# A change to a kernel

A Trainium2 kernel in Tile. Each change is traced through the code before it is run; then its result is given, and at the end why.

## The inputs

The reference program's inputs, by name, type and shape:

~~~text
x: float32 [4, 256, 256]
ctx_768: float32 [4, 4096, 192]
mask_BxS2_bf1: bool [4, 4096]
mask_BxS_bf1: bool [4, 256]
L0_xattn_Wq: float32 [256, 256]
L0_xattn_Wk: float32 [192, 256]
L0_xattn_Wv: float32 [192, 256]
L0_xattn_Wo: float32 [256, 256]
L0_attn_Wq: float32 [256, 512]
L0_attn_Wk: float32 [256, 512]
L0_attn_Wv: float32 [256, 512]
L0_attn_Wo: float32 [512, 256]
L0_ffn_gate_W: float32 [8, 256]
L0_ffn_gate_b: float32 [8]
L0_ffn_wi_W: float32 [1024, 256]
L0_ffn_wi_b: float32 [1024]
L0_ffn_wo_W: float32 [256, 1024]
L0_ffn_wo_b: float32 [256]
L0_ffn_lora_A: float32 [8, 4, 256]
L0_ffn_lora_B: float32 [8, 1024, 4]
L1_xattn_Wq: float32 [256, 128]
L1_xattn_Wk: float32 [192, 128]
L1_xattn_Wv: float32 [192, 256]
L1_xattn_W_film_in: float32 [256, 512]
L1_xattn_b_film_in: float32 [512]
L1_xattn_W_film_out: float32 [256, 512]
L1_xattn_b_film_out: float32 [512]
L1_xattn_g_norm_in: float32 [256]
L1_xattn_b_norm_in: float32 [256]
L1_xattn_g_norm_out: float32 [256]
L1_xattn_b_norm_out: float32 [256]
L1_xattn_g_ffn: float32 [256]
L1_xattn_b_ffn: float32 [256]
L1_xattn_W1: float32 [256, 1024]
L1_xattn_b1: float32 [1024]
L1_xattn_W2: float32 [1024, 256]
L1_xattn_b2: float32 [256]
L1_xattn_log_dt: float32 [256]
L1_xattn_A_re: float32 [256, 64]
L1_xattn_A_im: float32 [256, 64]
L1_xattn_C_re: float32 [256, 64]
L1_xattn_C_im: float32 [256, 64]
L1_xattn_D_skip: float32 [256]
L1_xattn_mod_gate: float32 []
L1_attn_Wq: float32 [256, 256]
L1_attn_bq: float32 [256]
L1_attn_Wk: float32 [256, 256]
L1_attn_bk: float32 [256]
L1_attn_Wv: float32 [256, 256]
L1_attn_bv: float32 [256]
L1_attn_Wp: float32 [256, 256]
L1_attn_bp: float32 [256]
L1_ffn_weight: float32 [256, 256]
L1_ffn_bias: float32 [256]
L1_ffn_delta_w: float32 [256, 8]
L1_ffn_delta_act: float32 [1]
~~~

## The kernel

This version passes the check below. Parts that the changes do not touch are left out, as marked.

~~~python
import math
from contextlib import ExitStack
from functools import partial
import numpy as np
import concourse.bass as bass
import concourse.tile as tile
from concourse import mybir
from concourse.masks import make_identity
F32 = mybir.dt.float32
BF16 = mybir.dt.bfloat16
I32 = mybir.dt.int32
U32 = mybir.dt.uint32
U8 = mybir.dt.uint8
AF = mybir.ActivationFunctionType
ALU = mybir.AluOpType
AX = mybir.AxisListType
PSUM = bass.MemoryType.PSUM
P = 128
B, S, D = 4, 256, 256
NB = B * 2
G, DC = 4096, 192
GT = G // P
# ... lines 23 to 66 left out
def layernorm(c, pool, out, src, n=NB):
# ... lines 68 to 78 left out
def to_channels(c, psum, out, src, n=NB, gain=None, bias=None):
    nc = c.nc
    for k in range(2):
        for i0 in range(0, n, 4):
            m = min(4, n - i0)
            ps = psum.tile([P, 512], F32, tag="mm", name="ps_t")
            for i in range(m):
                nc.tensor.transpose(ps[:, i * P : (i + 1) * P], src[:, i0 + i, k * P : (k + 1) * P], c.ident)
            dst = out[:, k, i0 * P : (i0 + m) * P]
            if gain is not None:
                nc.vector.tensor_scalar(dst, ps[:, : m * P], gain[:, k : k + 1], bias[:, k : k + 1], ALU.mult, ALU.add)
# ... lines 90 to 93 left out
def normed_channels(c, pool, psum):
    xnT = pool.tile([P, 2, B * S], F32, tag="xnT", name="xnT")
    with c.tc.tile_pool(name="norm", bufs=1) as tmp:
        xn = tmp.tile([P, NB, D], F32, tag="xn", name="xn")
# ... lines 98 to 109 left out
def add_projected(c, psum, b, ons, wo, bias=None):
    nc = c.nc
    n = len(ons)
    for tt in range(2):
# ... lines 114 to 120 left out
        if bias is not None:
            nc.gpsimd.tensor_tensor(xi, xi, bias, ALU.add)
def l0_xattn_weights(c, pool):
    w = Ctx()
    w.wk = load_kk(c, pool, "x0_wk", c.nc.scalar)
    w.mu = pool.tile([64, S], U8, tag="mu", name="mu")
# ... lines 127 to 131 left out
def mask_rows(c, pool, mu):
    nc = c.nc
    mf = pool.tile([64, S], F32, tag="mf", name="mf")
    nc.vector.tensor_scalar(mf, mu, 1.0, BIG, ALU.subtract, ALU.mult)
# ... lines 136 to 139 left out
def context_keys(c, pool, b, c4, queue=None):
    t = pool.tile([P, 1536], F32, tag="ctxT", name="ctxT")
    (queue or c.nc.sync).dma_start(t, c.a["ctxT"][b, c4])
    return t
def load_kk(c, pool, name, queue=None):
# ... lines 145 to 148 left out
    for i in range(2):
        queue.dma_start(t[64 * i : 64 * i + 64, 1, :], c.a[name][P:DC, :])
    return t
def l0_xattn(c, w):
# ... lines 153 to 155 left out
    with ExitStack() as es:
        one = es.enter_context(tc.tile_pool(name="x0_one", bufs=1))
        ring = es.enter_context(tc.tile_pool(name="x0_ring", bufs=7, space=PSUM))
        acc = es.enter_context(tc.tile_pool(name="x0_acc", bufs=1, space=PSUM))
        two = es.enter_context(tc.tile_pool(name="x0_two", bufs=2))
# ... lines 161 to 163 left out
        for i in range(2):
            kt = one.tile([P, 2, G], F32, tag=f"kt{i}", name=f"kt{i}")
            kts.append(kt)
            v = one.tile([P, GT * 8 * W + 16], F32, tag=f"v{i}", name=f"v{i}")
            vs.append(v)
            m = one.tile([P, 2, P], F32, tag=f"mexp{i}", name=f"mexp{i}")
            mexps.append(m)
# ... lines 171 to 175 left out
        def keys(b, gp):
            gs = slice(gp * P, (gp + 1) * P)
            for c4 in range(4):
                ctxT = context_keys(c, two, b, c4, nc.scalar if (b, gp) == (0, 0) else nc.sync)
                pss = [bank("ps_k0"), bank("ps_k1")]
                for j, ps in enumerate(pss):
                    nc.tensor.matmul(ps, w.wk[:, 0, gs], ctxT[:, j * 512 : (j + 1) * 512], start=True, stop=False)
                for j, ps in enumerate(pss):
                    hs = slice(64 * j, 64 * j + 64)
                    nc.tensor.matmul(ps, w.wk[hs, 1, gs], ctxT[hs, 1024:1536], start=False, stop=True)
                ks = two.tile([P, 2, 512], F32, tag="ks", name="ks")
                for j, ps in enumerate(pss):
                    nc.scalar.copy(ks[:, j, :], ps)
                for i in range(2):
                    for h in range(4):
                        r = 64 * i + 16 * h
                        nc.sync.dma_start(
                            kts[gp][32 * h : 32 * h + 16, i, c4 * 1024 : (c4 + 1) * 1024],
                            ks[r : r + 16].rearrange("p j n -> p (j n)"),
                        )
                yield
        def values(b, gp):
            v = vs[gp]
            gs = slice(gp * P, (gp + 1) * P)
            for c4 in range(4):
                ctxT = context_keys(c, two, b, c4)
                pss = [bank("ps_v0"), bank("ps_v1")]
                for i in range(4):
                    ks = slice(i * P, (i + 1) * P)
                    for j, ps in enumerate(pss):
                        k0 = j * 512 + i * P
                        nc.tensor.matmul(ps[:, ks], ctxT[:, k0 : k0 + P], w.wv[:, 0, gs], start=True, stop=False)
                    for j, ps in enumerate(pss):
# ... lines 209 to 216 left out
                for j, ps in enumerate(pss):
                    n0 = (8 * c4 + 4 * j) * 8
                    o = v[:, n0 * W : (n0 + 32) * W].rearrange("p (n d) -> p n d", d=W)
                    nc.scalar.copy(o[:, :, 0:16], ps.rearrange("p (n d) -> p n d", d=16))
                yield
# ... lines 222 to 224 left out
        for v, m in zip(vs, mexps):
# ... lines 226 to 231 left out
        def queries(u):
            b, g = divmod(u, 4)
            ps = bank("ps_q")
            for k in range(2):
                nc.tensor.matmul(
                    ps[:, :S],
                    w.wq[:, k, g * P : (g + 1) * P],
                    xnT[:, k, b * S : (b + 1) * S],
                    start=(k == 0),
                    stop=(k == 1),
                )
            q = two.tile([P, S], F32, tag="qa", name="qa")
            nc.vector.tensor_scalar(q, ps[:, :S], 0.25, c.cols[:, 3:4], ALU.mult, ALU.add)
            qas[u] = q
            mxs[u] = two.tile([P, 2, 4, 8], F32, tag="mx", name="mx")
        def with_largest(u):
            mexp = mexps[u % 2]
            nc.vector.tensor_reduce(
                mexp.rearrange("p t (h r) -> p t h r", r=32)[:, :, :, 16], mxs.pop(u), AX.X, ALU.max, negate=True
# ... lines 251 to 255 left out
            nc.vector.tensor_tensor(qb, ps[:, :S], qas.pop(u), ALU.add)
            qbs[u] = qb
        o_pss, late = {}, []
        def sums(k):
            if not late:
                return
            u, n, ew = late.pop(0)
# ... lines 263 to 277 left out
        def finish(u):
            b, g = divmod(u, 4)
            on = one.tile([P, S], F32, tag=f"on{g}", name=f"on{g}")
            attn_finish(c, two, ring, o_pss.pop(u)[:, :S], on)
            ons.append(on)
# ... lines 283 to 285 left out
        def step(s, a):
            ew = {}
            for hp in range(2):
# ... lines 289 to 320 left out
                if s:
                    weigh(1)
                    for h, ps in ts.items():
                        e = two.tile([P, 2, S], F32, tag=f"e{h}", name=f"e{h}")
                        nc.scalar.activation(e, ps.rearrange("p (k n) -> p k n", k=2), AF.Exp)
                        ew[h] = e
                if a:
                    for h, ps in ta.items():
                        nc.vector.tensor_reduce(mxs[u][:, tt, h, ch : ch + 1], ps, AX.X, ALU.max)
                sums(hp)
            if s:
                late.extend((s[0], 2 * s[1] + k, ew) for k in range(2))
        n = 16 * 16
        projections = {}
        for u in range(14):
            nb, ngp = divmod(u // 2 + 1, 2)
            projections[u] = (keys, values)[u % 2](nb, ngp), nb, ngp
        first_keys, first_values = keys(0, 0), values(0, 0)
        queries(0)
        for t in range(-LEAD, n):
            if t < 0:
                i = t + LEAD
                if i < 16 and i % 4 == 0:
                    next(first_keys, None)
                if i % 4 == 2 or i == 17:
                    next(first_values, None)
            u, kp = divmod(t, 16)
            ua, ka = divmod(t + LEAD, 16)
            if ua < 16 and ka == 0 and ua > 0:
                queries(ua)
# ... lines 351 to 353 left out
            if u in projections:
# ... lines 355 to 357 left out
                if kp % 3 == 0:
                    next(steps, None)
        for _ in range(2):
            sums(0)
def ctx_channels(c, psum, out, cx):
    nc = c.nc
    ps = psum.tile([P, 512], F32, tag="mm", name="ps_c0")
    for i in range(4):
        nc.tensor.transpose(ps[:, i * P : (i + 1) * P], cx[:, i, 0:P], c.ident)
    nc.vector.tensor_copy(out[:, 0, :], ps)
    ps = psum.tile([P, 512], F32, tag="mm", name="ps_c1")
    for i in range(4):
        nc.tensor.transpose(ps[0:64, i * P : (i + 1) * P], cx[:, i, P:DC], c.ident)
# ... lines 371 to 379 left out
def l0_attn(c, w, beside):
    nc, tc = c.nc, c.tc
    with ExitStack() as es:
        big = es.enter_context(tc.tile_pool(name="a0_big", bufs=3, space=PSUM))
        psum = es.enter_context(tc.tile_pool(name="a0_ps", bufs=2, space=PSUM))
        two = es.enter_context(tc.tile_pool(name="a0_two", bufs=2))
        def bank(name):
            return psum.tile([P, 512], F32, tag="mm", name=name)
        def tokens(b):
            xn = two.tile([P, 2, D], F32, tag="xn", name="xn")
            layernorm(c, two, xn, c.x[:, 2 * b : 2 * b + 2, :], n=2)
            xnT = two.tile([P, 2, S], F32, tag="xnT", name="xnT")
            ps = bank("ps_t")
            for k in range(2):
                for i in range(2):
                    nc.tensor.transpose(
                        ps[:, k * S + i * P : k * S + (i + 1) * P], xn[:, i, k * P : (k + 1) * P], c.ident
                    )
            nc.vector.tensor_copy(xnT.rearrange("p k n -> p (k n)"), ps)
            vn = two.tile([P, 2, 512], F32, tag="vn", name="vn")
            for tt in range(2):
                ps = bank("ps_v")
                for k in range(2):
                    nc.tensor.matmul(
                        ps, xnT[:, k, tt * P : (tt + 1) * P], w.wv[:, k, :], start=(k == 0), stop=(k == 1)
                    )
                nc.scalar.copy(vn[:, tt, :], ps)
            return xnT, vn
        def queries_keys(xnT, g):
            ps = bank("ps_qk")
            for i, wt in enumerate((w.wq, w.wk)):
# ... lines 411 to 428 left out
        def masked_scores(lhs, rhs, which, name):
            s = two.tile([P, 4, S + P], F32, tag=name, name=name)
            pss = [big.tile([P, 2, 512], F32, tag="big", name="ps_s") for _ in range(2)]
# ... lines 432 to 442 left out
            for j, ps in enumerate(pss):
                nc.vector.tensor_tensor(s[:, 2 * j : 2 * j + 2, :], ps[:, :, 0 : S + P], m, ALU.mult)
            return s
        def summed(terms, name, scale=None):
            ps = bank("ps_" + name)
            n = len(terms)
            for tt in range(2):
                for j, (values, scores) in enumerate(terms):
                    for h in range(4):
                        hs = slice(32 * h, 32 * h + 32)
                        nc.tensor.matmul(
                            ps[hs, tt * P : S],
                            values[:, tt, hs],
                            scores[:, h, tt * S : S + tt * P],
# ... lines 457 to 465 left out
        def first_half(u):
            b, g = divmod(u, 4)
            if g == 0:
                rows[b] = tokens(b)
# ... lines 470 to 482 left out
        late = first_half(0)
        oTs = []
        for u in range(16):
            nxt = first_half(u + 1) if u + 1 < 16 else None
            for _ in range(2):
                next(beside, None)
            oTs.append(second_half(u, *late))
            late = nxt
# ... lines 491 to 493 left out
        for _ in beside:
            pass
# ... lines 496 to 506 left out
def l0_ffn(c, w):
    nc, tc = c.nc, c.tc
    with ExitStack() as es:
        one = es.enter_context(tc.tile_pool(name="f0_one", bufs=1))
        psum = es.enter_context(tc.tile_pool(name="f0_ps", bufs=4, space=PSUM))
        xnT = normed_channels(c, one, psum)
        two = es.enter_context(tc.tile_pool(name="f0_two", bufs=2))
        ps = psum.tile([P, NB, 40], F32, tag="mm", name="ps_g")
        for i in range(NB):
# ... lines 516 to 519 left out
        logits = one.tile([P, NB, 8], F32, tag="logits", name="logits")
        nc.vector.tensor_tensor(logits, ps[:, :, 0:8], w.bg.unsqueeze(1).to_broadcast([P, NB, 8]), ALU.add)
        low = one.tile([P, NB, 32], F32, tag="low", name="low")
        nc.scalar.copy(low, ps[:, :, 8:40])
        top = one.tile([P, NB, 8], F32, tag="top", name="top")
        idx = one.tile([P, NB, 8], U32, tag="idx", name="idx")
        for i in range(NB):
            nc.vector.max(top[:, i, :], logits[:, i, :])
            nc.vector.max_index(idx[:, i, :], top[:, i, :], logits[:, i, :])
        first = one.tile([P, NB], F32, tag="first", name="first")
        nc.vector.tensor_copy(first, idx[:, :, 0])
        hot = one.tile([P, NB, 8], F32, tag="hot", name="hot")
        nc.vector.tensor_tensor(
            hot,
            w.iota.unsqueeze(1).to_broadcast([P, NB, 8]),
            first.unsqueeze(2).to_broadcast([P, NB, 8]),
            ALU.is_equal,
        )
        kept = one.tile([P, NB, 32], F32, tag="kept", name="kept")
        nc.vector.tensor_tensor(
            kept.rearrange("p n (e r) -> p (n e) r", r=4),
            low.rearrange("p n (e r) -> p (n e) r", r=4),
            hot.rearrange("p n e -> p (n e)").unsqueeze(2).to_broadcast([P, NB * 8, 4]),
            ALU.mult,
        )
        keptT = one.tile([32, B * S], F32, tag="keptT", name="keptT")
        for half in range(2):
            ps = psum.tile([P, 512], F32, tag="mm", name="ps_kt")
            for i in range(4):
                nc.tensor.transpose(ps[0:32, i * P : (i + 1) * P], kept[:, half * 4 + i, :], c.ident)
            nc.scalar.copy(keptT[:, half * 512 : (half + 1) * 512], ps[0:32, :])
        for half in range(2):
            ts = slice(half * 512, (half + 1) * 512)
            hT = two.tile([P, 8, 512], F32, tag="hT", name="hT")
            for j in range(8):
# ... lines 555 to 559 left out
                nc.scalar.activation(hT[:, j, :], ps, AF.Relu, bias=w.bi[:, j : j + 1])
            for i in range(4):
# ... lines 562 to 566 left out
                xi = c.x[:, half * 4 + i, :]
# ... lines 568 to 573 left out
def nearest(nc, out, x, scale):
    nc.vector.tensor_scalar(out, x, scale, MAGIC, ALU.mult, ALU.add)
    nc.vector.tensor_scalar(out, out, MAGIC, None, ALU.subtract)
def exp_less(c, pool, x, less, shape, tag):
    nc = c.nc
    t = {n: pool.tile(shape, F32, tag=f"{tag}_{n}", name=f"{tag}_{n}") for n in ("x", "k", "r", "p", "o")}
# ... lines 580 to 590 left out
def cmul(v, out, a, b, tmp):
# ... lines 592 to 594 left out
    v.tensor_tensor(o0, o0, tmp, ALU.subtract)
# ... lines 596 to 598 left out
def s4d_kernel(c, pool, psum):
# ... lines 600 to 609 left out
    for half in range(2):
        nc.sync.dma_start(ldt[64 * half : 64 * half + 64, :], c.a["s4_ldt"][half].partition_broadcast(64))
# ... lines 612 to 617 left out
    yield
# ... lines 619 to 630 left out
    yield
# ... lines 632 to 652 left out
    yield
# ... lines 654 to 662 left out
    for lev in range(8):
# ... lines 664 to 676 left out
        yield
    sums = new("sums", [P, 2, 16, 16])
    for g0 in range(0, 16, 4):
        pss = [psum.tile([P, 512], F32, tag="mm", name="ps_sn") for _ in range(2)]
        for g in range(4):
            for i in range(2):
                for half, ps in enumerate(pss):
                    hs = slice(64 * half, 64 * half + 64)
# ... lines 685 to 691 left out
        for half, ps in enumerate(pss):
            t = new("kept", [P, 4, P])
            v.tensor_tensor(t, ps.rearrange("p (g n) -> p g n", g=4), own.unsqueeze(1).to_broadcast([P, 4, P]), ALU.mult)
            v.tensor_reduce(
                sums[:, half, g0 : g0 + 4, :].rearrange("p g a -> p (g a)"),
                t.rearrange("p g (a e) -> p (g a) e", e=8),
                AX.X,
                ALU.add,
            )
        yield
    out = new("out", [32, 8, S])
    for a0 in range(0, 16, 4):
        ps = psum.tile([P, 512], F32, tag="mm", name="ps_st")
        for a in range(4):
            nc.tensor.transpose(
                ps[0:32, a * P : (a + 1) * P], sums.rearrange("p h g a -> p (h g) a")[:, :, a0 + a], c.ident
# ... lines 708 to 712 left out
        yield
    v.tensor_tensor(out[:, :, 0], out[:, :, 0], skip, ALU.add)
    for half in range(2):
        nc.sync.dma_start(
            c.kern[:, half, :].rearrange("(g e) l -> g e l", e=8), out[16 * half : 16 * half + 16, :, :]
        )
def l1_context_keys(c, es):
    nc, tc = c.nc, c.tc
    w = Ctx()
    one = es.enter_context(tc.tile_pool(name="x1_kt", bufs=1))
    two = es.enter_context(tc.tile_pool(name="x1_ks", bufs=2))
    w.psum = es.enter_context(tc.tile_pool(name="x1_ps", bufs=1, space=PSUM))
    w.wk = load_kk(c, one, "x1_wku")
    w.wq = load_k(c, one, "x1_wq4")
    w.keep = load(c, one, "x1_keep", [P, NB], dt=U8)
    w.kts = [one.tile([P, 4, G // 4], F32, tag=f"kt{i}", name=f"kt{i}") for i in range(2)]
    w.mask = one.tile([P, G // 4], BF16, tag="mask", name="mask")
    nc.vector.memset(w.mask, 0.0)
    w.pick = one.tile([P, B, P], BF16, tag="pick", name="pick")
    for b in range(B):
        nc.sync.dma_start(w.mask[b:P:32, :], c.mrowb[b].rearrange("(j k) -> j k", j=4))
        nc.vector.tensor_copy(w.pick[:, b, :], c.cols[:, 5 + b : 6 + b].to_broadcast([P, P]))
    def keys(b):
        kt = w.kts[b % 2]
        for c4 in range(4):
            ctxT = context_keys(c, two, b, c4)
            for j in range(2):
                hs = slice(64 * j, 64 * j + 64)
                ps = w.psum.tile([P, 512], F32, tag="mm", name="ps_k")
                nc.tensor.matmul(ps, w.wk[:, 0, :], ctxT[:, j * 512 : (j + 1) * 512], start=True, stop=False)
                nc.tensor.matmul(ps, w.wk[hs, 1, :], ctxT[hs, 1024:1536], start=False, stop=True)
                ks = two.tile([P, 512], F32, tag="ks", name="ks")
                nc.scalar.copy(ks, ps)
                for h in range(4):
                    nc.sync.dma_start(
                        kt[32 * c4 : 32 * c4 + 32, h, j * 512 : (j + 1) * 512], ks[32 * h : 32 * h + 32, :]
                    )
                yield
    w.keys = keys
    return w
def l1_context(c, w):
    nc, tc = c.nc, c.tc
    units = [(b, tt, h) for b in range(B) for tt in range(2) for h in range(4)]
    psum = w.psum
    with ExitStack() as es:
        one = es.enter_context(tc.tile_pool(name="x1_one", bufs=1))
        acc = es.enter_context(tc.tile_pool(name="x1_acc", bufs=1, space=PSUM))
        pst = es.enter_context(tc.tile_pool(name="x1_pt", bufs=2, space=PSUM))
# ... lines 761 to 771 stand in the diff
            nc.sync.dma_start(c.xt[:, 2 * b : 2 * b + 2, :], xt)
            xT = one.tile([P, 2, S], F32, tag="xT", name="xT")
            ps = psum.tile([P, 512], F32, tag="mm", name="ps_t")
            for k in range(2):
                for i in range(2):
                    nc.tensor.transpose(
                        ps[:, k * S + i * P : k * S + (i + 1) * P], xt[:, i, k * P : (k + 1) * P], c.ident
                    )
            nc.vector.tensor_copy(xT.rearrange("p k n -> p (k n)"), ps)
            return xT
        def queries(xT):
            q = one.tile([P, 4, S], F32, tag="q", name="q")
            for h in range(0, 4, 2):
                ps = psum.tile([P, 2, S], F32, tag="mm", name="ps_q")
                for j in range(2):
                    for k in range(2):
                        nc.tensor.matmul(
                            ps[:, j, :],
                            w.wq[:, k, (h + j) * P : (h + j + 1) * P],
                            xT[:, k, :],
                            start=(k == 0),
                            stop=(k == 1),
                        )
                nc.vector.tensor_scalar(q[:, h : h + 2, :], ps, 32.0 ** -0.5, None, ALU.mult)
            return q
        qs, cxs = {}, {}
# ... lines 798 to 812 stand in the diff
                for j in range(4):
                    rs = slice(32 * j, 32 * j + 32)
                    nc.tensor.matmul(pss[j // 2][:, j % 2, :], w.pick[rs, b, :], w.mask[rs, cs], start=True, stop=False)
                for j in range(4):
                    rs = slice(32 * j, 32 * j + 32)
                    nc.tensor.matmul(
                        pss[j // 2][:, j % 2, :],
                        qs[b][rs, h, tt * P : (tt + 1) * P],
                        kt[rs, h, cs],
                        start=False,
                        stop=True,
                    )
# ... lines 825 to 870 stand in the diff
                        for h, (e, diag) in enumerate(es):
                            nc.tensor.matmul(
                                ps[:, i * P : (i + 1) * P],
                                e[c4][:, half, i * P : (i + 1) * P],
                                diag,
                                start=(h == 0),
                                stop=(h == 3),
# ... lines 878 to 915 stand in the diff
                if tt == 0 and b > 0:
# ... lines 917 to 933 stand in the diff
    with c.tc.If(flag > 0):
        l1_context_general(c)
def l1_context_general(c):
    nc, tc = c.nc, c.tc
    w = Ctx()
    with ExitStack() as es:
        one = es.enter_context(tc.tile_pool(name="x1_one", bufs=1))
        big = es.enter_context(tc.tile_pool(name="x1_big", bufs=2, space=PSUM))
        psum = es.enter_context(tc.tile_pool(name="x1_ps", bufs=2, space=PSUM))
        acc = es.enter_context(tc.tile_pool(name="x1_acc", bufs=2, space=PSUM))
        w.wq = load_k(c, one, "x1_wq")
        w.wk = load_k192(c, one, "x1_wk")
        w.keep = load(c, one, "x1_keep", [P, NB], dt=U8)
        out = one.tile([P, NB, DC], F32, tag="cn", name="cn")
        xT = one.tile([P, 2, B * S], F32, tag="xT", name="xT")
        with tc.tile_pool(name="xg_xt", bufs=1) as tmp:
            xt = tmp.tile([P, NB, D], F32, tag="xt", name="xt")
            nc.sync.dma_start(xt, c.xt)
            to_channels(c, psum, xT, xt)
        two = es.enter_context(tc.tile_pool(name="x1_two", bufs=2))
        keep = one.tile([P, NB], F32, tag="keep", name="keep")
        nc.vector.tensor_copy(keep, w.keep)
        qzs = []
        for i in range(2):
            q = one.tile([P, 4, S], F32, tag=f"qz{i}", name=f"qz{i}")
            nc.gpsimd.memset(q, 0.0)
            for h in range(4):
                r = 64 * (h % 2) + 32
                nc.gpsimd.memset(q[r : r + 1, h, :], 1.0)
            qzs.append(q)
        def load_ctx(b):
            cx = two.tile([P, GT, DC], F32, tag="cx", name="cx")
            for ch in range(8):
                nc.sync.dma_start(
                    cx[:, ch * 4 : (ch + 1) * 4, :],
                    c.a["ctx"][b, ch * 512 : (ch + 1) * 512, :].rearrange("(n p) c -> p n c", p=P),
                )
            return cx
        def keys_queries(b, cx):
            kts = [one.tile([P, G], F32, tag=f"kt{g}", name=f"kt{g}") for g in range(2)]
            for ch in range(8):
                cs = slice(ch * 512, (ch + 1) * 512)
                mu = two.tile([P, 512], U8, tag="mu", name="mu")
                nc.sync.dma_start(mu, c.a["gmask"][b, cs].partition_broadcast(P))
                mb = two.tile([P, 512], F32, tag="mb", name="mb")
                nc.vector.tensor_scalar(mb, mu, 1.0, c.cols[:, 4:5], ALU.subtract, ALU.mult)
                ctxT = two.tile([P, 2, 512], F32, tag="ctxT", name="ctxT")
                ctx_channels(c, psum, ctxT, cx[:, ch * 4 : (ch + 1) * 4, :])
# ... lines 982 to 987 left out
            for g in range(2):
                ps = psum.tile([P, 512], F32, tag="mm", name="ps_q")
                for k in range(2):
                    nc.tensor.matmul(
                        ps[:, :S],
                        w.wq[:, k, g * P : (g + 1) * P],
                        xT[:, k, b * S : (b + 1) * S],
# ... lines 995 to 1001 left out
        units = [(b, tt, h) for b in range(B) for tt in range(2) for h in range(4)]
        cxs, kts = {0: load_ctx(0)}, {}
        def scores(u):
            b, tt, h = units[u]
            if (tt, h) == (0, 0):
                kts[b] = keys_queries(b, cxs[b])
            if (tt, h) == (0, 1) and b + 1 < B:
                cxs[b + 1] = load_ctx(b + 1)
            sc = two.tile([P, G], F32, tag="sc", name="sc")
            for c2 in range(4):
                ps = big.tile([P, 2, 512], F32, tag="big", name="ps_s")
                for j in range(2):
                    ch = 2 * c2 + j
                    nc.tensor.matmul(
                        ps[:, j, :],
                        qzs[b % 2][:, h, tt * P : (tt + 1) * P],
                        kts[b][h // 2][:, ch * 512 : (ch + 1) * 512],
                        start=True,
                        stop=True,
                    )
                nc.scalar.copy(sc[:, c2 * 1024 : (c2 + 1) * 1024], ps)
            return sc
        def chosen(u, sc):
            b, tt, h = units[u]
            top = two.tile([P, 32], F32, tag="top", name="top")
            wk = two.tile([P, G], F32, tag="wk", name="wk")
            neg = two.tile([P, 1], F32, tag="neg", name="neg")
            src = sc
            for r in range(4):
                t8 = top[:, 8 * r : 8 * r + 8]
                nc.vector.max(t8, src)
                if r == 0:
                    nc.vector.tensor_scalar(neg, top[:, 0:1], -1.0, None, ALU.mult)
                nc.vector.match_replace(wk, t8, src, TAKEN)
                src = wk
            nc.scalar.activation(sc, sc, AF.Exp, bias=neg)
            e32 = two.tile([P, 32], F32, tag="e32", name="e32")
            nc.scalar.activation(e32, top, AF.Exp, bias=neg)
            nc.vector.scalar_tensor_tensor(wk, wk, TAKEN, sc, ALU.is_equal, ALU.mult)
            r = two.tile([P, 1], F32, tag="r", name="r")
            nc.vector.tensor_reduce(r, e32, AX.X, ALU.add)
            nc.vector.reciprocal(r, r)
            nc.vector.tensor_scalar(r, r, 0.25, keep[:, 2 * b + tt : 2 * b + tt + 1], ALU.mult, ALU.mult)
            return wk, r
        def gathered(u, wk, r):
            b, tt, h = units[u]
            ps_c = acc.tile([P, 512], F32, tag="acc", name="ps_c")
            for n0 in range(0, GT, 4):
# ... lines 1050 to 1052 left out
                wT = two.tile([P, 512], F32, tag="wT", name="wT")
                nc.scalar.copy(wT, ps)
                for i in range(4):
                    nc.tensor.matmul(
                        ps_c[:, :DC],
                        wT[:, i * P : (i + 1) * P],
                        cxs[b][:, n0 + i, :],
# ... lines 1060 to 1063 left out
            if h == 0:
                nc.vector.tensor_scalar(o, ps_c[:, :DC], r, None, ALU.mult)
            else:
                nc.vector.scalar_tensor_tensor(o, ps_c[:, :DC], r, o, ALU.mult, ALU.add)
        sc = scores(0)
        late = None
        for u in range(len(units)):
            nxt = scores(u + 1) if u + 1 < len(units) else None
            got = chosen(u, sc)
            if late:
                late()
            late = partial(gathered, u, *got)
            sc = nxt
        late()
        nc.sync.dma_start(c.cn, out)
# ... lines 1079 to 1094 left out
def l1_ssm(c, w):
    nc, tc = c.nc, c.tc
    with ExitStack() as es:
        one = es.enter_context(tc.tile_pool(name="s1_one", bufs=1))
        two = es.enter_context(tc.tile_pool(name="s1_two", bufs=2))
        psum = es.enter_context(tc.tile_pool(name="s1_ps", bufs=8, space=PSUM))
        xt = one.tile([P, NB, D], F32, tag="xt", name="xt")
        nc.sync.dma_start(xt, c.xt)
        cn = one.tile([P, NB, DC], F32, tag="cn", name="cn")
        nc.sync.dma_start(cn, c.cn)
        kern = one.tile([P, 2, S], F32, tag="kern", name="kern")
        nc.sync.dma_start(kern, c.kern)
        cnT = one.tile([P, 2, B * S], F32, tag="cnT", name="cnT")
        for i0 in range(0, NB, 4):
            ctx_channels(c, psum, cnT[:, :, i0 * P : (i0 + 4) * P], cn[:, i0 : i0 + 4, :])
        vT = one.tile([P, 2, B * S], F32, tag="vT", name="vT")
        for k in range(2):
            ks = slice(k * P, (k + 1) * P)
            for half in range(2):
                ts = slice(half * 512, (half + 1) * 512)
# ... lines 1115 to 1130 left out
        xi = one.tile([P, NB, D], F32, tag="xi", name="xi")
        layernorm(c, one, xi, xt)
        for i in range(NB):
# ... lines 1134 to 1154 left out
        yh = one.tile([P, 2, 2, B, D], F32, tag="yh", name="yh")
        for f in range(2):
            for b in range(0, B, 2):
                pss = []
                for s in range(2):
# ... lines 1160 to 1165 left out
                    pss.append(ps)
                kc, ks = (kh[:, f, s, :].unsqueeze(1).to_broadcast([P, 2, D]) for s in range(2))
                for s, (k0, k1, op) in enumerate(((kc, ks, ALU.subtract), (ks, kc, ALU.add))):
# ... lines 1169 to 1173 left out
        for b in range(0, B, 2):
# ... lines 1175 to 1193 left out
        to_channels(c, psum, hT, xi, gain=w.gf, bias=w.bf)
        for half in range(2):
            ts = slice(half * 512, (half + 1) * 512)
            gT = two.tile([P, 8, 512], F32, tag="gT", name="gT")
            for j in range(8):
# ... lines 1199 to 1203 left out
                nc.scalar.activation(gT[:, j, :], ps, AF.Gelu, bias=w.b1[:, j : j + 1])
            for n in range(4):
                i = half * 4 + n
# ... lines 1207 to 1214 left out
        for i in range(NB):
# ... lines 1216 to 1219 left out
def l1_attn_weights(c, pool):
# ... lines 1221 to 1231 left out
    for i in range(3):
        if i < 2:
# ... lines 1234 to 1236 left out
            w.qk.append(t)
            t = pool.tile([P, 2, P], F32, tag=f"a1_mexp{i}", name=f"a1_mexp{i}")
            nc.gpsimd.memset(t, 0.0)
            w.mexp.append(t)
        t = pool.tile([P, 2, 16, 32], F32, tag=f"a1_v{i}", name=f"a1_v{i}")
        nc.gpsimd.memset(t[:, :, :, 16:32], 1.0)
        w.v.append(t)
    return w
def newton_rsqrt(c, pool, var, n):
# ... lines 1246 to 1252 left out
    for _ in range(3):
# ... lines 1254 to 1257 left out
def row_norm(c, pool, name, b):
# ... lines 1259 to 1266 left out
    for i in range(2):
        v.tensor_scalar(
            xn[:, i, :], c.x[:, 2 * b + i, :], mv[:, i, 0:1], rs[:, i : i + 1], ALU.subtract, ALU.mult
        )
    return xn
def l1_attn_ffn(c, w, wf, out):
# ... lines 1273 to 1275 left out
    with ExitStack() as es:
        one = es.enter_context(tc.tile_pool(name="a1_one", bufs=1))
        two = es.enter_context(tc.tile_pool(name="a1_two", bufs=2))
        ring = es.enter_context(tc.tile_pool(name="a1_sc", bufs=6, space=PSUM))
        mm = es.enter_context(tc.tile_pool(name="a1_mm", bufs=2, space=PSUM))
# ... lines 1281 to 1287 left out
        def turned(out, src):
            ps = bank("ps_t")
            for k in range(2):
                for i in range(2):
                    nc.tensor.transpose(
                        ps[:, k * S + i * P : k * S + (i + 1) * P], src[:, i, k * P : (k + 1) * P], c.ident
                    )
            nc.scalar.copy(out.rearrange("p k n -> p (k n)"), ps)
        def prepared(b):
# ... lines 1297 to 1302 left out
            yield
            parts = []
            for p in range(2):
# ... lines 1306 to 1316 left out
                t = two.tile([P, 2, S], F32, tag=f"part{p}", name=f"part{p}")
                for j in range(2):
                    n = 2 * j + p
                    nc.scalar.activation(t[:, j, :], ps[:, j * S : (j + 1) * S], AF.Identity, bias=w.qkb[:, n : n + 1])
                parts.append(t)
                if p == 0:
                    yield
            yield
            cos, sin = (w.rope[:, i : i + 1, :].to_broadcast([P, 2, S]) for i in range(2))
            xe, xo = parts
            for p, (a0, a1, op) in enumerate(((xe, xo, ALU.subtract), (xo, xe, ALU.add))):
# ... lines 1328 to 1335 left out
                if p == 0:
                    yield
# ... lines 1338 to 1342 left out
            yield
# ... lines 1344 to 1355 left out
        qbs, mxs, ews, ons = {}, {}, {}, {}
        def with_largest(u):
            b, g = divmod(u, 4)
            mx, mexp = mxs.pop(u), w.mexp[u % 2]
            rows = mexp.rearrange("p t (h r) -> p t h r", r=32)[:, :, :, 16]
            nc.vector.tensor_reduce(rows[:, 1, :], mx[:, :, 0:2], AX.X, ALU.max, negate=True)
# ... lines 1362 to 1368 left out
        def step(u, ua, hp):
            ts, ta = {}, {}
            for j in range(2):
                if u is not None:
                    ts[2 * hp + j] = ring.tile([P, 512], F32, tag="sc", name="ps_s")
                if ua is not None:
                    ta[2 - 2 * hp + j] = ring.tile([P, 512], F32, tag="sc", name="ps_a")
            for part in range(2):
                for h, ps in ts.items():
                    hs = slice(32 * h, 32 * h + 32)
                    k = w.qk[u // 4 % 2][hs, u % 4, 1, :]
                    t0 = part * P
                    nc.tensor.matmul(
                        ps[:, 2 * t0 : S + t0], k[:, t0 : t0 + P], qbs[u][hs, t0:S], start=(part == 0), stop=False
                    )
                for h, ps in ta.items():
                    hs = slice(32 * h, 32 * h + 32)
                    q, k = (w.qk[ua // 4 % 2][hs, ua % 4, i, :] for i in range(2))
                    t0, n = (P, S) if part == 0 else (0, P)
                    nc.tensor.matmul(
                        ps[:, part * S : part * S + n], q[:, t0 : t0 + P], k[:, 0:n], start=(part == 0), stop=False
                    )
            for h, ps in ts.items():
                diag = ps.rearrange("p (a n) -> p a n", n=S)[:, :, 0:P]
                nc.tensor.matmul(diag, identb, maskb[:, 1], start=False, stop=True)
                e = two.tile([P, N], F32, tag=f"e{h}", name=f"e{h}")
                nc.scalar.activation(e, ps[:, :N], AF.Exp, scale=0.25)
                ews[u, h] = e
            for h, ps in ta.items():
                nc.tensor.matmul(ps[:, P:N], identb, maskb[:, 0].rearrange("p a n -> p (a n)"), start=False, stop=True)
                nc.vector.tensor_reduce(
                    mxs[ua][:, h, :], ps[:, :N].rearrange("p (a n) -> p a n", n=P), AX.X, ALU.max
                )
        def sums(u):
# ... lines 1403 to 1405 left out
            for tt in range(2):
                for h in range(4):
                    hs = slice(32 * h, 32 * h + 32)
                    nc.tensor.matmul(
                        o_ps[hs, tt * P : S],
                        v[:, tt, 4 * g + h, :],
                        ews[u, h][:, tt * S : S + tt * P],
# ... lines 1413 to 1432 left out
        def mapped(xT, wt, b):
            ps = bank("ps_w")
            for tt in range(2):
                for k in range(2):
                    nc.tensor.matmul(
                        ps[:, tt * D : (tt + 1) * D], xT[:, k, tt * P : (tt + 1) * P], wt[:, k, :], start=(k == 0), stop=(k == 1)
# ... lines 1439 to 1441 left out
        def finished(b):
            onT = two.tile([P, 2, S], F32, tag="onT", name="onT")
            turned(onT, ons.pop(b))
            mapped(onT, w.wp, b)
            yield
# ... lines 1447 to 1450 left out
            yield
            yield from mxfp4(
                c, two, xn.rearrange("p j (n k) -> p (j n) k", k=32), 16, wf.factor[:, 16:17].to_broadcast([P, 16])
            )
            xT = two.tile([P, 2, S], F32, tag="xT", name="xT")
            turned(xT, xn)
            mapped(xT, wT, b)
            nc.sync.dma_start(out[:, 2 * b : 2 * b + 2, :], c.x[:, 2 * b : 2 * b + 2, :])
        for _ in prepared(0):
            pass
        wT = one.tile([P, 2, D], F32, tag="wT", name="wT")
        turned(wT, wf.w)
        todo, ends = [], []
        for t in range(-LEAD, 16):
            u = t if t >= 0 else None
            ua = t + LEAD if t + LEAD < 16 else None
            if t % 4 == 2 and t < 10:
                todo.append(prepared(t // 4 + 2))
            if ua is not None:
                mxs[ua] = two.tile([P, 4, 4], F32, tag="mx", name="mx")[:, :, 0:3]
            for hp in range(2):
                step(u, ua, hp)
                if hp == 0 and t > 0:
                    sums(t - 1)
                    if t % 4 == 0:
                        ends.append(finished(t // 4 - 1))
                for some in (todo, ends):
                    while some:
                        try:
                            next(some[0])
                            break
                        except StopIteration:
                            some.pop(0)
            if ua is not None:
                with_largest(ua)
        sums(15)
        for _ in finished(B - 1):
            pass
def l1_ffn_weights(c, pool):
# ... lines 1490 to 1498 left out
    for _ in mxfp4(c, pool, w.w.rearrange("p j (n k) -> p (j n) k", k=32), 16, w.factor[:, 0:16]):
        pass
# ... lines 1501 to 1511 left out
def mxfp4(c, pool, x, n, factor):
# ... lines 1513 to 1517 left out
    v.tensor_reduce(scale, x, AX.X, ALU.max, apply_absolute_value=True)
# ... lines 1519 to 1524 left out
    yield
# ... lines 1526 to 1528 left out
    yield
    v.tensor_tensor(x, x, t, ALU.add)
    v.tensor_tensor(x, x, t, ALU.subtract)
    v.tensor_tensor(x, x, scale.unsqueeze(2).to_broadcast(shape), ALU.mult)
def program(tc, a, out):
# ... lines 1534 to 1536 left out
    with ExitStack() as es:
        const = es.enter_context(tc.tile_pool(name="const", bufs=1))
        c.x = const.tile([P, NB, D], F32, tag="x", name="x")
        xv = a["x"].rearrange("b (t p) d -> p (b t) d", p=P)
        for i in range(0, NB, 2):
# ... lines 1542 to 1547 left out
        dram = es.enter_context(tc.tile_pool(name="dram", bufs=1, space=bass.MemoryType.DRAM))
        c.mrow = dram.tile([B, G], F32, tag="mrow", name="mrow")
        c.mrowb = dram.tile([B, G], BF16, tag="mrowb", name="mrowb")
        c.kern = dram.tile([P, 2, S], F32, tag="kern", name="kern")
        c.xt = dram.tile([P, NB, D], F32, tag="xt", name="xt")
        c.qk = dram.tile([B, 4, 2, 8, 4, 2 * S], F32, tag="qk", name="qk")
        c.cn = dram.tile([P, NB, DC], F32, tag="cn", name="cn")
        with tc.tile_pool(name="w_a0", bufs=1) as pool_a0:
# ... lines 1556 to 1559 left out
            pool_f0 = es.enter_context(ExitStack())
            w_f0 = l0_ffn_weights(c, pool_f0.enter_context(tc.tile_pool(name="w_f0", bufs=1, side="right")))
            with tc.tile_pool(name="s4", bufs=1, side="right") as pool:
                l0_attn(c, w_a0, partial(s4d_kernel, c, pool))
        with ExitStack() as stack:
            w = l1_context_keys(c, stack)
            for _ in w.keys(0):
                pass
# ... lines 1568 to 1571 left out
        right = es.enter_context(tc.tile_pool(name="w_a1", bufs=1, side="right"))
        with tc.tile_pool(name="w_s1", bufs=1) as pool:
# ... lines 1574 to 1582 left out
def _arrays(i):
# ... lines 1584 to 1591 left out
    for b in range(B):
# ... lines 1593 to 1607 left out
    ctxT = i["ctx_768"].transpose(0, 2, 1).reshape(B, DC, 4, 2, 512)
    ctxT = np.concatenate(
        [ctxT[:, 0:P].transpose(0, 2, 1, 3, 4).reshape(B, 4, P, 1024), ctxT[:, P:].transpose(0, 2, 3, 1, 4).reshape(B, 4, P, 512)], 3
# ... lines 1611 to 1692 left out
~~~

## The check

Each version is built for the chip and then run in the instruction-level simulator with its race detector on. The run must end, and the outputs must be finite and agree with the reference within bounds. A version can fail by a data race, a semaphore race, a deadlock, NaN or inf, wrong values, a read of memory that it has not written, or a refusal by the build. The simulator fills memory that was never written with NaN and refuses most reads of bytes that still belong to an earlier tile. Tile gives a tile its slot at its first write; tiles of one tag take their slots in the order in which the code first writes them, while other ready work may be reordered; a deadlock over slots is found when the kernel is built.

## Change 1, to the kernel above

~~~diff
--- before.py
+++ after.py
@@ -761,11 +761,15 @@
         big = es.enter_context(tc.tile_pool(name="x1_big", bufs=2, space=PSUM))
         two = es.enter_context(tc.tile_pool(name="x1_two", bufs=2))
         four = es.enter_context(tc.tile_pool(name="x1_four", bufs=4))
+        ews = es.enter_context(tc.tile_pool(name="x1_e", bufs=1))
         scs = es.enter_context(tc.tile_pool(name="x1_sc", bufs=8))
-        ews = es.enter_context(tc.tile_pool(name="x1_e", bufs=16))
         keep = one.tile([P, NB], F32, tag="keep", name="keep")
         nc.vector.tensor_copy(keep, w.keep)
-        counts = one.tile([P, len(units), 4], F32, tag="counts", name="counts")
+        off = one.tile([P, NB], F32, tag="off", name="off")
+        tiles = [ews.tile([P, 2, 512], F32, tag=f"e{i}", name=f"e{i}") for i in range(16)]
+        def weights(u):
+            h, odd = u % 4, u // 4 % 2
+            return [tiles[4 * c4 + h if odd else 4 * h + c4] for c4 in range(4)]
         def tokens(b):
             xt = one.tile([P, 2, D], F32, tag="xt", name="xt")
             layernorm(c, one, xt, c.x[:, 2 * b : 2 * b + 2, :], n=2)
@@ -798,15 +802,16 @@
         def load_ctx(b):
             cxs[b] = []
             for c4 in range(4):
-                t = four.tile([P, 8, DC], F32, tag="cx", name="cx")
+                t = four.tile([P, 8, DC + 1], F32, tag="cx", name="cx")
+                nc.gpsimd.memset(t[:, :, DC : DC + 1], 1.0)
                 nc.sync.dma_start(
-                    t, c.a["ctx"][b, c4 * 1024 : (c4 + 1) * 1024, :].rearrange("(n p) c -> p n c", p=P)
+                    t[:, :, 0:DC], c.a["ctx"][b, c4 * 1024 : (c4 + 1) * 1024, :].rearrange("(n p) c -> p n c", p=P)
                 )
                 cxs[b].append(t)
         def scores(u):
             b, tt, h = units[u]
             kt = w.kts[b % 2]
-            sc = []
+            sc[u] = []
             for c2 in range(2):
                 cs = slice(c2 * 512, (c2 + 1) * 512)
                 pss = [big.tile([P, 2, 512], F32, tag="big", name="ps_s") for _ in range(2)]
@@ -825,46 +830,47 @@
                 for ps in pss:
                     t = scs.tile([P, 2, 512], F32, tag="sc", name="sc")
                     nc.scalar.copy(t, ps)
-                    sc.append(t)
-            return sc
-        def chosen(u, sc):
-            b, tt, h = units[u]
-            cand = two.tile([P, 32, 8], F32, tag="cand", name="cand")
-            for n in range(32):
+                    sc[u].append(t)
+                yield
+        sc, cands = {}, {}
+        def best(u, part):
+            if part == 0:
+                cands[u] = two.tile([P, 32, 8], F32, tag="cand", name="cand")
+            for n in range(16 * part, 16 * part + 16):
                 c4, i = divmod(n, 8)
-                nc.vector.max(cand[:, n, :], sc[c4][:, i // 4, (i % 4) * P : (i % 4 + 1) * P])
+                nc.vector.max(cands[u][:, n, :], sc[u][c4][:, i // 4, (i % 4) * P : (i % 4 + 1) * P])
+        def chosen(u):
             top = two.tile([P, 32], F32, tag="top", name="top")
-            flat = cand.rearrange("p n k -> p (n k)")
+            flat = cands.pop(u).rearrange("p n k -> p (n k)")
             for r in range(4):
                 t8 = top[:, 8 * r : 8 * r + 8]
                 nc.vector.max(t8, flat)
+                if r == 0:
+                    neg = two.tile([P, 1], F32, tag="neg", name="neg")
+                    nc.vector.tensor_scalar(neg, top[:, 0:1], -1.0, None, ALU.mult)
                 if r < 3:
                     nc.vector.match_replace(flat, t8, flat, TAKEN)
-            neg = two.tile([P, 1], F32, tag="neg", name="neg")
-            nc.vector.tensor_scalar(neg, top[:, 0:1], -1.0, None, ALU.mult)
-            e = []
-            for c4 in range(4):
-                t = ews.tile([P, 2, 512], F32, tag="e", name="e")
-                nc.scalar.activation(t, sc[c4], AF.Exp, bias=neg)
-                nc.vector.scalar_tensor_tensor(t, sc[c4], top[:, 31:32], t, ALU.is_ge, ALU.mult)
-                e.append(t)
+            for t, src in zip(weights(u), sc[u]):
+                nc.scalar.activation(t, src, AF.Exp, bias=neg)
             e32 = two.tile([P, 32], F32, tag="e32", name="e32")
             nc.scalar.activation(e32, top, AF.Exp, bias=neg)
+            return top, e32
+        def weighted(u, top, e32):
+            b, tt, h = units[u]
+            for t, src in zip(weights(u), sc.pop(u)):
+                nc.vector.scalar_tensor_tensor(t, src, top[:, 31:32], t, ALU.is_ge, ALU.mult)
             r = two.tile([P, 1], F32, tag="r", name="r")
             nc.vector.tensor_reduce(r, e32, AX.X, ALU.add)
             nc.vector.reciprocal(r, r)
             nc.vector.tensor_scalar(r, r, 0.25, keep[:, 2 * b + tt : 2 * b + tt + 1], ALU.mult, ALU.mult)
             diag = two.tile([P, P], F32, tag=f"diag{h}", name=f"diag{h}")
             nc.gpsimd.tensor_scalar(diag, c.ident, r, None, ALU.mult)
-            return e, diag
-        def counted(u, e):
-            for c4 in range(4):
-                t = one.tile([P, 2, 512], U8, tag="sign", name="sign")
-                nc.scalar.activation(t, e[c4], AF.Sign, accum_out=counts[:, u, c4 : c4 + 1])
+            return weights(u), diag
         def gathered(b, tt, es):
             ps_c = acc.tile([P, 512], F32, tag="acc", name="ps_c")
             n = 0
             for c4 in range(4):
+                wTs = []
                 for half in range(2):
                     ps = pst.tile([P, 512], F32, tag="pt", name="ps_w")
                     for i in range(4):
@@ -878,38 +884,38 @@
                             )
                     wT = two.tile([P, 512], F32, tag="wT", name="wT")
                     nc.scalar.copy(wT, ps)
+                    wTs.append(wT)
+                yield
+                for half, wT in enumerate(wTs):
                     for i in range(4):
                         t, j = c4 % 2 * 2 + half, c4 // 2 * 4 + i
                         nc.tensor.matmul(
-                            ps_c[:, :DC], wT[:, i * P : (i + 1) * P], cxs[b][t][:, j, :], start=(n == 0), stop=(n == 31)
+                            ps_c[:, : DC + 1], wT[:, i * P : (i + 1) * P], cxs[b][t][:, j, :], start=(n == 0), stop=(n == 31)
                         )
                         n += 1
-                    yield
+                yield
             o = two.tile([P, DC], F32, tag="o", name="o")
             nc.scalar.copy(o, ps_c[:, :DC])
-            nc.sync.dma_start(c.cn[:, 2 * b + tt, :], o)
-        xT = tokens(0)
-        qs[0] = queries(xT)
+            i = 2 * b + tt
+            nc.vector.tensor_tensor(off[:, i : i + 1], ps_c[:, DC : DC + 1], keep[:, i : i + 1], ALU.subtract)
+            nc.sync.dma_start(c.cn[:, i, :], o)
+        qs[0] = queries(tokens(0))
         load_ctx(0)
-        sc = {0: scores(0), 1: scores(1)}
+        for u in range(2):
+            for _ in scores(u):
+                pass
+        best(0, 0)
+        best(0, 1)
         group, late, more = [], iter(()), iter(())
+        n = len(units)
         for u, (b, tt, h) in enumerate(units):
-            for _ in range(3):
-                next(late, None)
-            group.append(chosen(u, sc.pop(u)))
-            if u + 2 < len(units):
-                if (u + 2) % 8 == 0:
-                    for _ in more:
-                        pass
-                    qs[b + 1] = queries(xT)
-                sc[u + 2] = scores(u + 2)
-            counted(u, group[-1][0])
-            if b + 1 < B:
-                if u % 8 == 3:
-                    xT = tokens(b + 1)
-                if u % 8 == 0:
-                    more = w.keys(b + 1)
-            next(more, None)
+            got = chosen(u)
+            if u + 1 < n:
+                best(u + 1, 0)
+            group.append(weighted(u, *got))
+            if u + 1 < n:
+                best(u + 1, 1)
+            next(late, None)
             if h == 3:
                 for _ in late:
                     pass
@@ -917,17 +923,27 @@
                     load_ctx(b)
                 late = gathered(b, tt, group)
                 group = []
+            if b + 1 < B and u % 8 == 6:
+                qs[b + 1] = queries(xT)
+            ahead = scores(u + 2) if u + 2 < n else iter(())
+            next(ahead, None)
+            next(late, None)
+            next(ahead, None)
+            if b + 1 < B:
+                if u % 8 == 0:
+                    more = w.keys(b + 1)
+                next(more, None)
+                if u % 8 == 3:
+                    xT = tokens(b + 1)
         for _ in late:
             pass
-        sums = one.tile([P, len(units)], F32, tag="sums", name="sums")
-        nc.vector.tensor_reduce(sums, counts, AX.X, ALU.add)
         most = one.tile([P, 1], F32, tag="most", name="most")
-        nc.vector.tensor_reduce(most, sums, AX.X, ALU.max)
+        nc.vector.tensor_reduce(most, off, AX.X, ALU.max, apply_absolute_value=True)
         ps = psum.tile([P, 512], F32, tag="mm", name="ps_b")
         nc.tensor.transpose(ps[0:1, 0:P], most, c.ident)
         worst = one.tile([1, 1], F32, tag="worst", name="worst")
         nc.vector.tensor_reduce(worst, ps[0:1, 0:P], AX.X, ALU.max)
-        nc.vector.tensor_scalar(worst, worst, 32.5, None, ALU.is_gt)
+        nc.vector.tensor_scalar(worst, worst, 1e-5, None, ALU.is_gt)
         nc.vector.tensor_copy(c.bad, worst)
 def l1_context_again(c):
     flag = c.nc.values_load(c.bad, min_val=0, max_val=1)
~~~

### Trace

1. The diff, hunk by hunk.
   - Pools: `x1_e` becomes bufs=1 with 16 tags `e0`..`e15` (16 × 4096 bytes, as 16 slots of one tag had). `counts` goes and `off` [P, 8] comes. `weights(u)` maps a unit to four fixed tiles.
   - `load_ctx`: tile `cx` is 193 columns wide. GpSimd memsets column 192 and the DMA fills 0:192.
   - `scores`: becomes a generator that fills `sc[u]`, with one yield per `c2`.
   - `chosen` splits into `best`, `chosen` and `weighted`. `counted` is removed.
   - `gathered`: transposes of both halves, yield, then 193-column matmuls into `ps_c`, yield. `off` is taken from `ps_c` column 192.
   - Main loop: reordered. The block `if (u + 2) % 8 == 0: for _ in more: pass` is removed, and `queries(xT)` moves to `u % 8 == 6`.
   - Tail: maximum of |off| against 1e-5.

2. Could a fixed weight tile be overwritten before its group is gathered? Unit u = 8b + 4tt + h. For even groups, `tiles[4 * h + c4]`; for odd ones, `tiles[4 * c4 + h]`.
   - At u=3, `late = gathered(0, 0, group)` is made, and the `next(late)` between the two `next(ahead)` calls runs c4=0's transposes, reading tiles 0, 4, 8, 12.
   - At u=4, `chosen(4)` writes tiles 0, 4, 8, 12. The two `next(late)` calls then run c4=0's matmuls and c4=1's transposes, on tiles 1, 5, 9, 13.
   - u=5 writes 1, 5, 9, 13; u=6 writes 2, 6, 10, 14 after c4=2's transposes ran in u=5; u=7 writes 3, 7, 11, 15 after c4=3's ran in u=6.
   - The odd group made at u=7 transposes tiles 0..3 first, and u=8 writes 0..3.
   
   Every read comes first in program order, so the tracked write-after-read dependency protects it.

3. Slots of `sc`, bufs=8. `scores(0)` and `scores(1)` take 8. In trip u, `weighted(u)` does `sc.pop(u)` and its reads precede `scores(u + 2)`, which needs those four slots. `best(u + 1, ...)` reads `sc[u+1]`, made in trip u-1 (or before the loop for u=0). Two `next(ahead)` calls reach both yields, so all four tiles exist. Last trips: u=30 has u+2=32, so an empty iterator, and u=31 skips `best`. `cands` has two slots: `cands[u]` is popped in `chosen(u)` while `cands[u+1]` starts just after. No cycle is found there.

4. Context tiles. The memset covers [128, 8, 1] in SBUF on GpSimd, and the DMA covers disjoint columns, so all 193 are written. The matmul output is 193 fp32 = 772 bytes, inside one 2 KiB bank. `load_ctx(b)` at tt=0, h=3 follows the drain of `late` for (b-1, 1), so the four slots are free. `cx` grows 32 bytes per slot while `counts` (512 bytes) and `sign` (1024) go, so space shrinks on the printed sizes.

5. `gathered`. Two `ps_w` banks, each consumed by its scalar copy before the first yield; two `wT` slots, both consumed after the first yield before the next pair is made. `ps_c` has one slot; its readers, the scalar copy and the `off` subtract, come before the drained generator ends. The subtract has one PSUM tensor input and one SBUF input, which the Trainium skill's page on PSUM permits for VectorE (two PSUM inputs would be wrong). The columns of `off` are i = 2b + tt = 0..7, all written before the final reduce.

6. The queries. `tokens(b + 1)` runs at the end of u%8 == 3 and `queries(xT)` at 6. The single slot `q` was last read by `scores(7)`, issued in trip 5, so trip 6 may replace it. `qs[1]` exists when `scores(8)` starts.

7. The keys. Do all rows of `w.kts[1]` exist when `scores(8)` reads them, now that the drain of `more` is gone? `keys(b)` has 4 × 2 = 8 yields, and each writes `kt[32 * c4 : 32 * c4 + 32, h, j * 512 : (j + 1) * 512]` for the four h before its yield. `more = w.keys(b + 1)` is set at the end of trip 0, with one `next(more, None)` per trip.
   - Trip 0: (c4, j) = (0,0). Trip 1: (0,1). Trip 2: (1,0). Trip 3: (1,1). Trip 4: (2,0). Trip 5: (2,1).
   - Trip 6: `ahead = scores(8)`, and both `next(ahead, None)` calls stand above that trip's `next(more, None)`.
   
   So `scores(8)` is traced after six steps. Rows 0..95 of `kts[1]` are written; rows 96..127 are not.

8. Does `scores(8)` touch those rows? It takes `kt = w.kts[1]` and loops `for j in range(4)` with `rs = slice(32 * j, 32 * j + 32)`, using `kt[rs, h, cs]` as the moving operand. At j=3, c2=0 it reads `kt[96:128, 0, 0:512]`; at c2=1, columns 512:1024. Their first writes are steps (3,0) and (3,1), traced in trips 6 and 7, after both reads.

9. Could another line fill them earlier? `w.kts` is allocated with no memset; only `w.mask` gets one. The printed caller runs only `w.keys(0)`, which fills `kts[0]`. The program lines after that are left out and are not guessed at. Could scheduling help? Dependencies follow trace order: the later DMA must wait for the read, so reordering cannot bring the bytes in first. The tile has its slot since step (0,0), so this builds without a slot wait.

10. Later batches. In trip 14 `scores(16)` reads `kts[0]` rows 96..127, which still hold batch 0's keys, so the values would be stale there too. In trip 22 the same holds for `kts[1]`. These are met after trip 6.

11. Tail. `off` should be rounding-sized for correct weights, and `apply_absolute_value` folds the sign before the threshold. This does not matter before trip 6's read.

12. Weighing. The weight-tile rotation, score slots, context columns and PSUM slots close. The removed drain leaves a read on every schedule of 32 partitions of `kts[1]` that nobody has written as that tile: they hold either fill or bytes left by the layer-0 tiles. The forecast is a refused or unwritten read at `kt[96:128, 0, 0:512]` in `scores(8)`. If the bytes were fill and the read were let through, NaN in the scores would be the alternative form.

Verdict before the run: it reads memory that it has not written, or goes out of bounds (chance of passing: 3 in 100).

### Result

The version read memory that it had not written, or went out of bounds.

~~~text
RuntimeError: Attempt to read data for sbuf tensor kt1_14340 (id: 1513) accessed memory that's potentially conflicting with
  - kt0_113 (line 165, 
~~~

## Trying a fix

Steps 7 to 9 found this: `kt1_14340` is likely the `kts[1]` that `scores(8)` reads before its last two key steps, and `kt0_113` (line 165) is the `l0_xattn` tile whose bytes remain. The message is cut there. Draining `more` in trip 6 also mends step 10's reads.

~~~diff
--- before.py
+++ after.py
@@ -925,4 +925,6 @@
                 group = []
             if b + 1 < B and u % 8 == 6:
+                for _ in more:
+                    pass
                 qs[b + 1] = queries(xT)
             ahead = scores(u + 2) if u + 2 < n else iter(())
~~~

Six steps of `keys(b + 1)` precede trips 6, 14 and 22; the drain adds steps (3,0) and (3,1) before `scores(u + 2)`, so all 128 rows of the next `kt` are written first. The later `next(more, None)` calls find an empty generator. No tile or byte is added, and `ps_k` is consumed before `ps_q`. A fault hidden behind this read, such as the new `off` column against 1e-5, remains the main risk and looks small. Chance of passing: 90 in 100.

The patched version passed the check.

The pass confirms that with `more` drained at `u % 8 == 6` the read of `kts[1]` is in order; the patched version was not run on a chip. It does not show that `off` stays below 1e-5, and a larger `off` need not fail the check: it sets `c.bad`, and under `flag > 0` `l1_context_again` runs `l1_context_general`, which writes `c.cn` again. The call of `l1_context_again` is in lines left out. The patch cures the fault, and covers trips 14 and 22. It gives up the one-step pace for the last two key steps, now traced together before `queries(xT)`. The drain could equally stand just after `queries(xT)`, before `ahead`.

## Why change 1 failed

The rule comes from the check: the simulator refuses most reads of bytes that still belong to an earlier tile, this matmul's moving operand among them; and dependencies follow trace order. The earlier kernel had the same pace, but `for _ in more: pass` under `if (u + 2) % 8 == 0` drained the rest before `scores(u + 2)`.

By the code, a chip would be harmed: its matmul would take leftover bytes as keys of batch 1. That is not run.

The trace in hindsight. The forecast was right, and by the right cause. Steps 7 and 8 decided it, and both hold. The result settles step 12's doubt about what the rows held: bytes of a layer-0 tile, so the read was refused. Step 9 declined to guess at the lines left out after `w.keys(0)`; the message is consistent with nothing there filling `kts[1]`. Step 10's stale keys in trips 14 and 22 were not reached by the failing run.

To carry over. When a change moves or removes the drain of a generator that fills a buffer, or moves the buffer's first reader, count the generator's steps up to the first reader in trace order, including whether the advance stands before or after that reader in the trip.
